# A change to a kernel

A Trainium2 kernel in raw Bass. Each change is traced through the code before it is run; then its result is given, and at the end why.

## The inputs

From the reference program:

~~~python
kernel_name = 'mk_prb_d2_jaxref_r8_11c064'
~~~

The reference program's inputs, by name, type and shape:

~~~text
L0_attn_h: float32 [4, 256, 256]
L0_attn_Wq_c: float32 [256, 64]
L0_attn_Wq_up: float32 [64, 2048]
L0_attn_Wk: float32 [256, 128]
L0_attn_Wv: float32 [256, 128]
L0_attn_W_comp: float32 [4096, 128]
L0_attn_q_norm_w: float32 [128]
L0_attn_k_norm_w: float32 [128]
L0_attn_sink: float32 [16]
L0_attn_Wg: float32 [4, 512, 256]
L0_attn_Wo: float32 [1024, 256]
L0_ffn_sw1: float32 [2, 256, 176]
L0_ffn_sb1: float32 [2, 176]
L0_ffn_sw2: float32 [2, 176, 256]
L0_ffn_sb2: float32 [2, 256]
L0_ffn_rw1: float32 [32, 256, 176]
L0_ffn_rb1: float32 [32, 176]
L0_ffn_rw2: float32 [32, 176, 256]
L0_ffn_rb2: float32 [32, 256]
L0_ffn_router_w: float32 [256, 32]
L0_ffn_router_b: float32 [32]
L1_attn_Wq: float32 [256, 256]
L1_attn_bq: float32 [256]
L1_attn_Wk: float32 [128, 256]
L1_attn_bk: float32 [128]
L1_attn_Wv: float32 [128, 256]
L1_attn_bv: float32 [128]
L1_attn_Wo: float32 [256, 256]
L1_attn_bo: float32 [256]
L1_attn_rand_matrix: float32 [8, 16]
L1_ffn_gate_kernel: float32 [256, 8]
L1_ffn_wi_0: float32 [8, 256, 256]
L1_ffn_wi_1: float32 [8, 256, 256]
L1_ffn_wo: float32 [8, 256, 256]
~~~

## The kernel

This version passes the check below. Parts that the changes do not touch are left out, as marked.

~~~python
from contextlib import ExitStack
import numpy as np
import concourse.bass as bass
from concourse import mybir
F32 = mybir.dt.float32
BF16 = mybir.dt.bfloat16
F16 = mybir.dt.float16
I32 = mybir.dt.int32
U32 = mybir.dt.uint32
ALU = mybir.AluOpType
ACT = mybir.ActivationFunctionType
AX = mybir.AxisListType.X
P = 128
B, S, HID = 4, 256, 256
T = B * S
NT = T // P
KC = HID // P
TPB = S // P
LN_EPS, RMS_EPS = 1e-5, 1e-6
H, D, QC, M, ROPE, WIN, CAP = 16, 128, 64, 16, 64, 64, 50.0
# ... lines 21 to 24 left out
NSR = P // NSUB
NWIN = S // NSR
NWK = WIN + NSR
NKEY = NWK + NB
NG = H // 4
# ... lines 30 to 35 left out
NT0 = T * K0 // P + E0 - 1
H1, D1, HKV, E1, K1, MI = 16, 16, 8, 8, 2, 256
R1 = 8
EW1 = KC * 2 * MI + KC * HID
NT1 = T * K1 // P + E1 - 1
NHK = H1 + HKV
NQK = NHK * D1 // P
HF1 = NHK * R1
HR1 = P // D1 * R1
VRN = HKV * D1 + E1
NBEAT1 = NT1 + 5
FIRST_STEP, LAST_STEP = -1, NT + 2
# ... lines 48 to 50 left out
NBEAT = NT0 + 4
# ... lines 52 to 58 left out
def constants():
    f = np.float32
    t = np.arange(S, dtype=f)[:, None]
    c = {}
    a0 = t * (f(1) / f(10000.0) ** (np.arange(0, ROPE, 2, dtype=f) / f(ROPE)))[None]
    a1 = t * (f(1) / f(10000.0) ** (np.arange(0, D1, 2, dtype=f) / f(D1)))[None]
    tile = lambda a: a.reshape(TPB, P, -1).transpose(1, 0, 2).reshape(P, -1)
    c["rope0"] = np.concatenate([tile(np.cos(a0)), tile(np.sin(a0))], 1)
# ... lines 67 to 73 stand in the diff
    end = np.arange(NB) * M + M - 1
    c["blocks"] = np.concatenate([np.where(end[None] < (r + i * NSR)[:, None], 0.0, -1e30) for i in range(NWIN)], 1)
    c["ident"] = np.eye(P)
    c["before"] = p[:, None] < p[None]
    c["iota"] = np.tile(np.arange(P)[None], (P, 1))
    c["tokens"] = np.arange(NT + 1)[None] * P + p[:, None] + 1
# ... lines 80 to 87 left out
    def wait(self):
        self.eng.wait_ge(self.sem, self.base + self.n)
    def link(self, ins):
        self(ins)
        self.wait()
def bc(ap, shape):
    return ap.to_broadcast(shape)
def build(nc, a, out):
    ctx = ExitStack()
    sb = lambda name, cols, dt=F32, rows=P: ctx.enter_context(nc.sbuf_tensor(name, [rows, cols], dt))
    sem = lambda name: ctx.enter_context(nc.semaphore(name))
    v3 = lambda ap, n: ap.rearrange("p (a b) -> p a b", a=n)
    with ctx:
# ... lines 101 to 103 left out
        sums1 = [nc.dram_tensor(f"expert_sums1_{i}", [T + P, HID], F32).ap() for i in range(2)]
        heads1 = nc.dram_tensor("heads1", [T, HID], F32).ap()
        RW = sb("expert_weights", 27648)
        X = sb("residual", NT * HID)
        XN = sb("normed", 2 * NT * HID)
        WC = sb("out_weights", H * HID)
        WQ = sb("q_up_weights", H * D)
        SW1 = sb("shared_w1", NSH * KC * DH)
        SW2 = sb("shared_w2", NSH * 2 * HID)
# ... lines 113 to 116 left out
        QCT = sb("qc_T", NT * P)
        KWIN = sb("keys", B * NWIN * NKEY)
        IDN = sb("ident", P)
# ... lines 120 to 128 left out
        ZERO = sb("zeros", ROW)
# ... lines 130 to 150 left out
        ps = [ctx.enter_context(nc.psum_tensor(f"bank{i}", [P, 512], F32)) for i in range(8)]
# ... lines 152 to 172 left out
        PBS = cut1(2 * NSUB * NG * NKEY)
        PB = PBS.rearrange("p (j g n) -> p j g n", j=2, g=NSUB * NG)
        QT = cut1(H * P)
        PTB = [cut1(4 * P) for _ in range(2)]
        VWS = cut1(2 * NWIN * D)
        VW = [VWS[:, i * NWIN * D:(i + 1) * NWIN * D] for i in range(2)]
        AO = cut1(H * P)
# ... lines 180 to 189 left out
        def route_room(layer):
            room, n = (PBS, NT * K0 * E0) if layer == 0 else (WC, NT * K1 * E1)
# ... lines 192 to 198 left out
        chosen, rank_ok, gates_sub, gates_exp, slots_ok = (sem("route_" + n) for n in ("chosen", "rank", "gates_sub", "gates_exp", "slots"))
# ... lines 200 to 226 left out
        def route_dve_slots(dve, st, E, K, bank, layer):
# ... lines 228 to 255 left out
            if layer == 0:
                nc.vector.tensor_reduce(gs3[:, :, K0:], pr, AX, ALU.add).then_inc(slots_ok, 1)
                dve.wait_ge(slots_ok, 1)
# ... lines 259 to 267 left out
        def map_dve_start(dve, st):
            slots = gs3[:, :, K0:]
            st.link(nc.vector.tensor_scalar(START[:, 3 * E0:], START[:, 0:E0], TOK[:, 0:1], None, ALU.is_lt))
            nc.vector.reduce_sum(GSUM[:, 0:1], START[:, 3 * E0:], AX).then_inc(exp_ok, 1)
# ... lines 272 to 283 left out
        def map_act(act, t):
# ... lines 285 to 287 left out
            nc.scalar.activation(mb[t % 2], mt[t % 2], ACT.Copy, scale=TOK[:, t:t + 1]).then_inc(map_c, 1)
# ... lines 289 to 295 left out
        def map_dve_end(dve):
# ... lines 297 to 301 left out
            nc.vector.tensor_scalar(TEX[0:1, :], ps[3][0:1, EXPPS:EXPPS + NT0], -1.0, None, ALU.add).then_inc(slots_ok, 1)
# ... lines 303 to 328 left out
        def layernorm_pool(pool, n, tiles):
            r = RSTD[:, tiles[0]:tiles[-1] + 1]
            pool.wait_ge(ln_stats, n)
            nc.gpsimd.tensor_scalar(r.unsqueeze(2), v3(MV[:, :], NT)[:, tiles[0]:tiles[-1] + 1, 1:2], LN_EPS, None,
# ... lines 333 to 343 stand in the diff
        SQ, ROT = TA[:, 0:H * D], TA[:, H * D:H * D + 4 * (H // 2) * HR]
        rw13 = v3(RW[:, 0:base], E1)
        wos3 = v3(WOS, H // 2)
        kwin = KWIN[:, :].rearrange("p (b i n) -> p b i n", b=B, i=NWIN)
# ... lines 348 to 351 left out
        ld_e1, ld_w1, ld_s1 = (sem(n) for n in ("ld_experts1", "ld_attn1", "ld_small1"))
# ... lines 353 to 363 left out
        added = [sem(f"sums_added{i}") for i in range(2)]
        sum_ld = [sem(f"sums_loaded{i}") for i in range(2)]
        SUMS = [YG[:, 0:NT * HID], SQ]
        TILES1 = (range(0, 4), range(4, NT - 1), range(NT - 1, NT))
        def wait(eng, s, n):
            if not isinstance(n, int) or n > 0:
                eng.wait_ge(s, n)
# ... lines 371 to 375 left out
        def load_values(sp, b, i):
# ... lines 377 to 380 left out
            lo = max(i - 2, 0) * NSR
            n = min(NWK, P - lo) if lo < P else 0
            if n:
                sp.dma_start(vw[0:n, i, :], VA[lo:lo + n, b * TPB * D:(b * TPB + 1) * D]).then_inc(vw_ld[b % 2], 16)
# ... lines 385 to 391 left out
        def up_queries(pe, t, k):
# ... lines 393 to 396 left out
            nc.tensor.matmul(ps[0][:, :], QCT[:, t * P:(t + 1) * P], wq3[:, k, :], start=True, stop=True).then_inc(q_ps, 1)
        def turn_queries(pe, t, k):
# ... lines 399 to 408 left out
            ins.then_inc(t_ps, 1)
# ... lines 410 to 428 left out
        def values(pe, t, s):
# ... lines 430 to 434 left out
            nc.tensor.matmul(ps[6][:, :], VW[b % 2][0:NKEY, i * D:(i + 1) * D], PTB[s % 2][0:NKEY, :], start=True, stop=True).then_inc(pv_ps, 1)
        def project(pe, t, k):
            if k == 0:
                pe.wait_ge(ao_sb, (t + 1) * NSUB)
                wait(pe, op_sb, t)
# ... lines 440 to 475 left out
        def take_queries(act, t, k):
            act.wait_ge(q_ps, t * NG + k + 1)
# ... lines 478 to 482 left out
            nc.scalar.activation(QB[t % 2][:, k * 512:(k + 1) * 512], ps[0][:, :], ACT.Copy).then_inc(q_ev, 1)
        def take_queries_T(act, t, k):
            act.wait_ge(t_ps, t * NG + k + 1)
            nc.scalar.activation(qt4[:, :, 4 * k:4 * k + 4, :].transpose([0, 2, 1, 3]),
                                 ps[0][:, :].rearrange("p (h s r) -> p h s r", h=4, s=NSUB), ACT.Copy).then_inc(t_sb, 1)
# ... lines 488 to 500 left out
        def probs_T(act, t, s):
# ... lines 502 to 504 left out
            nc.scalar.activation(PTB[s % 2][0:NKEY, :], ps[4][0:NKEY, :], ACT.Copy).then_inc(pt_sb, 1)
# ... lines 506 to 606 left out
        def take_out(dve, t):
            x = x3[:, t, :]
            dve.wait_ge(opg, t + 1)
            nc.vector.tensor_tensor(x, ps[7][:, 0:HID], x, ALU.add).then_inc(op_sb, 1)
        def add_sums(dve, hf):
            cols = slice(hf * NT * HID // 2, (hf + 1) * NT * HID // 2)
            for i in range(2):
                dve.wait_ge(sum_ld[i], 16)
                wait(dve, summed, 2 * hf + i)
                nc.vector.tensor_tensor(X[:, cols], X[:, cols], SUMS[i][:, cols], ALU.add).then_inc(summed, 1)
# ... lines 617 to 645 left out
        dve1 = sem("dve1")
# ... lines 647 to 689 left out
        def add_tile(pool, g):
            pool.wait_ge(y_sb, g + 1)
            if g >= 2:
                pool.wait_ge(added[g % 2], 16 * (g // 2))
            nc.gpsimd.indirect_dma_start(sums0[g % 2], bass.IndirectOffsetOnAxis(ap=MAP[:, g:g + 1], axis=0), yt0[g % 2], None,
                                         compute_op=ALU.add).then_inc(added[g % 2], 16)
# ... lines 696 to 701 left out
        SHARED_UP, SHARED_DOWN = (4, 5, 4, 5, 4, 0, 2, 0), (0, 1, 0, 2)
# ... lines 703 to 728 left out
        def expert_act(act, i):
            g = i
            if g < NT0:
# ... lines 732 to 734 left out
                nc.scalar.activation(xT0[g % NXT], ps[1][:, 0:HID], ACT.Copy).then_inc(xT_sb, 1)
# ... lines 736 to 744 left out
            if g >= 0:
                act.wait_ge(y_ps, g + 1)
                if g >= 2:
                    act.wait_ge(added[g % 2], 16 * (g // 2))
                act.wait_ge(gate_ok, g + 1)
                nc.scalar.activation(yt0[g % 2], ps[3][:, 0:HID], ACT.Copy, scale=GY[:, g:g + 1]).then_inc(y_sb, 1)
        def in_ring(tiles, length, r):
            return (tiles + length - 1 - r) // length * 16
# ... lines 753 to 758 left out
        def take_tokens(act, t):
            act.wait_ge(x1t_ps, t + 1)
            nc.scalar.activation(xnT3[:, :, t * P:(t + 1) * P], v3(ps[t % 2][:, 0:HID], KC), ACT.Copy).then_inc(x1t_sb, 1)
        HALF = NT // 2 * P
        WQK, WOT = v3(WR1[:, 0:KC * NQK * P], KC), v3(WR1[:, KC * NQK * P:KC * (NQK * P + HID)], KC)
        wvr3, va3 = v3(WVR, KC), v3(VA[:, :], NT)
        QCOS = [QT[:, 0:NQK * HALF], KWIN[:, NQK * HALF:2 * NQK * HALF]]
        QSIN = [WQ[:, 0:NQK * HALF], PBS[:, 0:NQK * HALF]]
        QSQ = [KWIN[:, 0:NQK * HALF], PBS[:, NQK * HALF:2 * NQK * HALF]]
        TURN = [AO[:, i * 2 * HF1:(i + 1) * 2 * HF1] for i in range(2)]
        WHOLE = [AO[:, (2 + i) * 2 * HF1:(3 + i) * 2 * HF1] for i in range(2)]
        SSN, RNT = AO[:, 8 * HF1:8 * HF1 + NT * NHK], AO[:, 8 * HF1 + NT * NHK:8 * HF1 + 2 * NT * NHK]
        U, OT = VWS[:, 0:NT * HF1], VWS[:, NT * HF1:NT * HF1 + TPB * HID]
        NPH = H1 * HKV * R1
        DIFF = [YG[:, i * NPH:(i + 1) * NPH] for i in range(2)]
        yt1 = [YG[:, 2 * NPH + i * HID:2 * NPH + (i + 1) * HID] for i in range(4)]
        VIN, PRD, VOUT = WC[:, 0:NT * HID], WC[:, NT * HID:NT * HID + H1 * D1 * HKV], QT
        xt1, xT1, hs1, hT1 = ([TA[:, (o + i) * HID:(o + i + 1) * HID] for i in range(n)] for o, n in ((0, 4), (4, 3), (7, 3), (10, 2)))
# ... lines 777 to 798 stand in the diff
                ins = nc.tensor.matmul(ps[QKB[c]][:, :], WQK[:, k, c * P:(c + 1) * P], xnT3[:, k, hf * HALF:(hf + 1) * HALF],
                                       start=(k == 0), stop=(k == KC - 1))
            ins.then_inc(qk_ps, 1)
        def square_qk(act, hf, c):
            act.wait_ge(qk_ps, hf * NQK + c + 1)
            nc.scalar.activation(QSQ[hf][:, c * HALF:(c + 1) * HALF], ps[QKB[c]][:, :], ACT.Square, bias=BQK[:, c:c + 1]).then_inc(qk_sq, 1)
        def rope_qk(dve, hf, c):
            dve.wait_ge(qk_sq, hf * NQK + c + 1)
            for i, room in enumerate((QCOS, QSIN)):
# ... lines 808 to 830 stand in the diff
                                       start=(k == 0), stop=(k == KC - 1))
            ins.then_inc(vr_ps, 1)
        def take_values(dve, st, i):
            tiles = VR_TILES[i]
            n = len(tiles)
            dve.wait_ge(vr_ps, tiles[-1] + 1)
            got = v3(ps[VRB[i]][:, 0:n * VRN], n)
            st(nc.vector.tensor_copy(v3(route_room(1)[2][:, 0:NT * E1], NT)[:, tiles[0]:tiles[-1] + 1, :], got[:, :, HKV * D1:]))
            nc.vector.tensor_tensor(va3[:, tiles[0]:tiles[-1] + 1, :], got[:, :, 0:HKV * D1],
                                    bc(BV.unsqueeze(1), [P, n, HKV * D1]), ALU.add).then_inc(vr_ok, 1)
        def map1_dve(dve, st):
# ... lines 842 to 847 left out
            mtg = v3(MTG1, NSL)
            st(nc.vector.tensor_tensor(mtg[:, :, 0:NT1].rearrange("p (t k) n -> p t k n", t=NT), MT1.rearrange("p (t k n) -> p t k n", t=NT, k=K1),
                                       bc(TOK[:, 0:NT].unsqueeze(2).unsqueeze(3), [P, NT, K1, NT1]), ALU.mult))
            st(nc.vector.tensor_tensor(mtg[:, :, NT1:], v3(MT1, NSL), bc(GATE[:, 0:NSL].unsqueeze(2), [P, NSL, NT1]), ALU.mult))
            st.wait()
# ... lines 853 to 867 stand in the diff
            dve.wait_ge(map_ps, NT + 1)
            m = ps[2][:, MAPC:MAPC + NT1]
            st(nc.vector.tensor_copy(GY1, ps[2][:, MAPC + NT1:MAPC + 2 * NT1]))
# ... lines 871 to 878 left out
        def add_tile1(pool, g):
            n = NT0 + g
            pool.wait_ge(y_sb, n + 1)
            pool.wait_ge(added[n % 2], 16 * (n // 2))
            nc.gpsimd.indirect_dma_start(sums1[n % 2], bass.IndirectOffsetOnAxis(ap=MAP[:, g:g + 1], axis=0), yt1[g % 4], None,
                                         compute_op=ALU.add).then_inc(added[n % 2], 16)
# ... lines 885 to 891 left out
        def expert1_pe(pe, i, e):
            g = i
            if g < NT1:
                n = NT0 + g
                pe.wait_ge(gathered[n % 4], 16 * (n // 4 + 1))
                if g == 0:
                    pe.wait_ge(map_ok, 2)
                pe.wait_ge(xT_sb, n)
                for k in range(KC):
                    ins = nc.tensor.transpose(ps[2][:, k * P:(k + 1) * P], xt1[g % 4][:, k * P:(k + 1) * P], IDN[:, :])
                ins.then_inc(xT_ps, 1)
            g = i - 2
            if 0 <= g < NT1:
                pe.wait_ge(xT_sb, NT0 + g + 1)
                if g < 2:
                    pe.wait_ge(qk_rp, 2 * (NQK + g + 1))
                wait(pe, h_sb, g - 1)
                w = rw13[:, bass.ds(e[g], 1), :]
                for k in range(KC):
                    ins = nc.tensor.matmul(ps[HB[g % 2]][:, :], xT1[g % 3][:, k * P:(k + 1) * P], w[:, 0, k * 2 * MI:(k + 1) * 2 * MI],
                                           start=(k == 0), stop=(k == KC - 1))
                ins.then_inc(h_ps, 1)
            g = i - 4
            if 0 <= g < NT1:
# ... lines 916 to 922 stand in the diff
            g = i - 5
            if g >= 0:
                pe.wait_ge(hT_sb, NT0 + g + 1)
                pe.wait_ge(y_sb, NT0 + g)
                w = rw13[:, bass.ds(e[g], 1), :]
                for k in range(KC):
                    ins = nc.tensor.matmul(ps[1][:, 0:HID], hT1[g % 2][:, k * P:(k + 1) * P],
                                           w[:, 0, 2 * KC * MI + k * HID:2 * KC * MI + (k + 1) * HID], start=(k == 0), stop=(k == KC - 1))
                ins.then_inc(y_ps, 1)
        def expert1_act(act, i):
            g = i
            if g < NT1:
                act.wait_ge(xT_ps, NT0 + g + 1)
                wait(act, h_ps, g - 2)
                nc.scalar.activation(xT1[g % 3], ps[2][:, 0:HID], ACT.Copy).then_inc(xT_sb, 1)
            g = i - 2
            if 0 <= g < NT1:
# ... lines 940 to 942 left out
                nc.scalar.activation(hs1[g % 3], ps[HB[g % 2]][:, 0:MI], ACT.Silu).then_inc(mid, 1)
            g = i - 4
            if 0 <= g < NT1:
# ... lines 946 to 948 left out
                nc.scalar.activation(hT1[g % 2], ps[4][:, 0:MI], ACT.Copy).then_inc(hT_sb, 1)
            g = i - 5
            if g >= 0:
                act.wait_ge(y_ps, NT0 + g + 1)
                if g >= 4:
                    act.wait_ge(added[(NT0 + g) % 2], 16 * ((NT0 + g) // 2 - 1))
                nc.scalar.activation(yt1[g % 4], ps[1][:, 0:HID], ACT.Copy, scale=GY1[:, g:g + 1]).then_inc(y_sb, 1)
        def middle(dve, g):
# ... lines 957 to 966 stand in the diff
            u = v3(U, NT * NHK)[:, t * NHK:(t + 1) * NHK, :]
            dve.wait_ge(u_ok, t // 2 + 1)
            nc.vector.tensor_tensor(DIFF[t % 2].rearrange("p (h k e) -> p h k e", h=H1, k=HKV),
                                    bc(u[:, 0:H1].unsqueeze(2), [P, H1, HKV, R1]),
                                    bc(u[:, H1:].unsqueeze(1), [P, H1, HKV, R1]), ALU.subtract).then_inc(apart, 1)
        def sines_of(act, t):
            act.wait_ge(apart, t + 1)
            nc.scalar.activation(DIFF[t % 2], DIFF[t % 2], ACT.Sin, scale=3.1415925).then_inc(sines, 1)
        def squares_of(act, t):
            act.wait_ge(sines, t + 1)
            nc.scalar.activation(DIFF[t % 2], DIFF[t % 2], ACT.Square).then_inc(squared, 1)
        def meet(dve, st, t, part):
            w = MEET.rearrange("p (h k) -> p h k", h=H1)
            prd = PRD.rearrange("p (h d k) -> p h d k", h=H1, d=D1)
            if part == 0:
                dve.wait_ge(squared, t + 1)
                st.link(nc.vector.tensor_reduce(w, DIFF[t % 2].rearrange("p (h k e) -> p h k e", h=H1, k=HKV), AX, ALU.add))
                st.link(nc.vector.tensor_scalar(w, w, -4.0 / D1, float(R1 * 2) / D1, ALU.mult, ALU.add))
            elif part == 1:
                st.link(nc.vector.tensor_tensor(prd, bc(w.unsqueeze(2), [P, H1, D1, HKV]),
                                                bc(va3[:, t, :].rearrange("p (d k) -> p d k", k=HKV).unsqueeze(1), [P, H1, D1, HKV]), ALU.mult))
            else:
# ... lines 989 to 994 stand in the diff
                    t = b * TPB + j
                    ins = nc.tensor.transpose(ps[0][:, (j * KC + k) * P:(j * KC + k + 1) * P], VIN[:, t * HID + k * P:t * HID + (k + 1) * P], IDN[:, :])
            ins.then_inc(oT_ps, 1)
        def take_heads(act, b):
            act.wait_ge(oT_ps, b + 1)
            wait(act, ao_ps, b)
            nc.scalar.activation(OT, ps[0][:, :], ACT.Copy).then_inc(oT_sb, 1)
        def project1(pe, b):
            pe.wait_ge(oT_sb, b + 1)
            wait(pe, ao_rd, b)
            for j in range(TPB):
                for k in range(KC):
                    ins = nc.tensor.matmul(ps[7][:, j * HID:(j + 1) * HID], OT[:, (j * KC + k) * P:(j * KC + k + 1) * P], WOT[:, k, :],
                                           start=(k == 0), stop=(k == KC - 1))
            ins.then_inc(ao_ps, 1)
        def take_project1(dve, b):
# ... lines 1011 to 1018 stand in the diff
                if k == 1:
                    for t in TILES1[0]:
# ... lines 1021 to 1027 left out
                values_router(pe, t)
            for c in range(NQK):
                queries_keys(pe, 0, c)
# ... lines 1031 to 1047 stand in the diff
                    e = experts1(pe, i)
                expert1_pe(pe, i, e)
                if i in PROJECT1_AFTER:
                    b = PROJECT1_AFTER[i]
# ... lines 1052 to 1059 stand in the diff
            for c in range(NQK):
# ... lines 1061 to 1076 stand in the diff
                if 1 <= t < NT:
                    if i % 3 == 2:
# ... lines 1079 to 1094 stand in the diff
            dve.wait_ge(op_sb, NT)
            layernorm_stats(dve, st, TILES1[2])
            for b in range(2):
                dve.wait_ge(vw_ld[b], 16 * N_VW * 2)
            take_values(dve, st, 0)
            layernorm_dve(dve, st, 4, TILES1[2])
            take_values(dve, st, 1)
# ... lines 1102 to 1147 stand in the diff
                else:
                    for b in range(B):
                        x, y = (z[:, b * TPB * HID:(b + 1) * TPB * HID] for z in (X[:, :], SUMS1[r]))
                        ins = nc.vector.tensor_tensor(x, x, y, ALU.add)
                        ins.then_inc(f_ok, 1)
            dve.wait_ge(f_ok, B)
            take_project1(dve, B - 1)
        with nc.Block() as block:
            @block.sync
            def _(sp):
# ... lines 1158 to 1163 left out
                sp.dma_start(SW2[0:DHR, :], a["shared_out"]).then_inc(ld_sh, 16)
# ... lines 1165 to 1168 left out
                sp.dma_start(KWR, a["L0_attn_k_norm_w"].partition_broadcast(NB * B)).then_inc(ld_aw, 16)
                sp.dma_start(SINK[:, 0:H], a["L0_attn_sink"].partition_broadcast(P)).then_inc(ld_aw, 16)
                sp.dma_start(WCP, a["w_comp"]).then_inc(ld_cp, 16)
                sp.dma_start(WQ[0:QC, :], a["L0_attn_Wq_up"]).then_inc(ld_ct, 16)
# ... lines 1173 to 1176 left out
                def load_expert1(e, k):
                    w = rw13[:, e, :]
                    for m, n in enumerate(("L1_ffn_wi_0", "L1_ffn_wi_1")):
                        sp.dma_start(w[:, (2 * k + m) * MI:(2 * k + m + 1) * MI], a[n][e, k * P:(k + 1) * P, :]).then_inc(ld_e1, 16)
                    sp.dma_start(w[:, 2 * KC * MI + k * HID:2 * KC * MI + (k + 1) * HID],
                                 a["L1_ffn_wo"][e, k * P:(k + 1) * P, :]).then_inc(ld_e1, 16)
# ... lines 1183 to 1190 stand in the diff
                    if i == 2:
                        sp.dma_start(WVR, a["v_router1"]).then_inc(ld_s1, 16)
                        sp.dma_start(ROPE1, a["table_rope1"]).then_inc(ld_s1, 16)
                def lay_sums1(i):
# ... lines 1195 to 1201 stand in the diff
                sp.wait_ge(zero_set, 1)
                for i in range(2):
                    sp.dma_start(sums0[i][0:T, :].rearrange("(c p) d -> p c d", p=P), bc(ZERO[:, 0:HID].unsqueeze(1), [P, NT, HID])).then_inc(zero0, 16)
                    sp.dma_start(sums0[i][T:, :], ZERO[:, 0:HID]).then_inc(zero0, 16)
                sp.dma_start(xn0[T:, :], ZERO[:, :]).then_inc(gs_st, 16)
                sp.wait_ge(slots_ok, 1)
                sp.dma_start(SLOTID, a["table_slots"]).then_inc(gs_st, 16)
                sp.dma_start(xn0[0:T, HID:].rearrange("(t p) d -> p t d", p=P), gs3).then_inc(gs_st, 16)
                e = {}
                sp.wait_ge(slots_ok, 2)
                for i in range(NBEAT):
# ... lines 1213 to 1233 left out
                    if i == 34:
                        sp.wait_ge(wf_ps, H // 2)
                        sp.dma_start(WR1[:, 0:KC * (NQK * P + HID)], a["attention1"]).then_inc(ld_w1, 16)
                    if i == 48:
                        sp.wait_ge(pv_ps, NWIN)
                    if 48 <= i < 49 + NWIN:
# ... lines 1240 to 1245 stand in the diff
                    sp.wait_ge(added[i], in_ring(NT0, 2, i))
# ... lines 1247 to 1252 stand in the diff
                for tiles in (range(NT - 1), range(NT - 1, NT)):
                    lo, hi = tiles[0], tiles[-1] + 1
                    sp.wait_ge(xn_ok, NT + hi)
                    sp.dma_start(xn1[lo * P:hi * P, :].rearrange("(t p) d -> p t d", p=P), xn3[:, lo:hi, :]).then_inc(x1_st, 16)
                for b in range(B):
                    for t in range(b * TPB, (b + 1) * TPB):
                        sp.wait_ge(o_ok, t + 1)
                        sp.dma_start(heads1[t * P:(t + 1) * P, :], VOUT[:, t * HID:(t + 1) * HID]).then_inc(hst, 16)
                    sp.wait_ge(hst, 16 * TPB * (b + 1))
                    for j in range(TPB):
                        t = b * TPB + j
# ... lines 1264 to 1269 stand in the diff
                    if b == B - 1:
                        sp.wait_ge(ao_rd, B)
                    sp.dma_start(rows[b], x3[:, b * TPB:(b + 1) * TPB, :]).then_inc(f_st, 16)
                sp.wait_ge(f_st, 16 * B)
            @block.gpsimd
            def _(pool):
# ... lines 1276 to 1299 left out
                nc.gpsimd.tensor_scalar(CM[0:NB * B, 1:2], CM[0:NB * B, 0:1], 1.0 / D, RMS_EPS, ALU.mult, ALU.add).then_inc(kvp, 1)
                pool.wait_ge(kvp, 2)
                nc.gpsimd.tensor_tensor(CM[0:NB * B, 2:3], CM[0:NB * B, 1:2], MHALF[0:NB * B, 0:1], ALU.pow).then_inc(crr, 1)
# ... lines 1303 to 1318 left out
                    gather_tile1(pool, g)
                for i in range(NBEAT1):
                    if i + 4 < NT1:
# ... lines 1322 to 1331 stand in the diff
                    act.wait_ge(xt_ps, t + 1)
                    nc.scalar.activation(xnT3[:, :, t * P:(t + 1) * P], v3(ps[t % 2][:, 0:HID], KC), ACT.Copy).then_inc(xt_sb, 1)
                act.wait_ge(ld_sh, 48)
                act.wait_ge(const_set, 3)
                def shared_relu(i):
                    hf, s, c = i // 4, i // 2 % 2, i % 2
# ... lines 1338 to 1342 left out
                def take_kv(i):
# ... lines 1344 to 1346 left out
                    nc.scalar.activation(va3[:, 2 * i:2 * i + 2, :], kv[:, :, D:2 * D], ACT.Copy).then_inc(kv_sb, 1)
# ... lines 1348 to 1352 left out
                act.dma_start(xn0[0:T, 0:HID].rearrange("(t p) d -> p t d", p=P), xn3).then_inc(x_st, 16)
                for n in range(2):
                    act.wait_ge(qc_ps, n + 1)
                    nc.scalar.activation(QCT[0:QC, n * 512:(n + 1) * 512], ps[4 + n][0:QC, :], ACT.Copy).then_inc(qc_sb, 1)
# ... lines 1357 to 1377 left out
            def _(dve):
# ... lines 1379 to 1430 left out
                nc.vector.scalar_tensor_tensor(out=ckn, in0=CKR[:, D:], scalar=1.0, in1=CKR[:, D:], op0=ALU.mult,
                                               op1=ALU.mult, accum_out=CM[0:NB * B, 0:1]).then_inc(css, 1)
                raw, nm0 = SINK[:, 16:16 + NG], SINK[:, 32:36]
                for h in range(4):
                    rows = slice(h * NSR, (h + 1) * NSR)
# ... lines 1436 to 1442 left out
                for hf in range(2):
                    dve.wait_ge(kt_ps, hf + 1)
# ... lines 1445 to 1467 left out
                for i in (4, 5):
                    gate_dve(dve, i)
                nc.vector.tensor_copy(GSUM[:, 0:1], SINK[:, 32:33]).then_inc(sink_ok, 1)
# ... lines 1471 to 1477 stand in the diff
            def _(pe):
                pe.wait_ge(ld_c, N_C)
                for t in range(NT):
# ... lines 1481 to 1494 left out
                def shared_up(i):
                    hf, s, c = i // 4, i // 2 % 2, i % 2
# ... lines 1497 to 1500 left out
                def shared_down(i):
                    for j in range(2):
                        t, bank = (2 * i + j) % (NT // 2), ps[SHARED_DOWN[i]][:, j * HID:(j + 1) * HID]
# ... lines 1504 to 1560 left out
                nc.tensor.transpose(ps[7][:, 0:B * NB], CKP[:, :], IDN[0:B * NB, 0:B * NB]).then_inc(kt_ps, 1)
# ... lines 1562 to 1575 left out
def arrange(x):
    f = np.float32
    c = {n: np.asarray(x[n]) for n in AS_THEY_ARE}
    rows = lambda w, n: w.reshape(n, P, -1).transpose(1, 0, 2).reshape(P, -1)
# ... lines 1580 to 1596 left out
    c["w_qc"] = rows(g("attn_Wq_c"), KC)
    c["fold_g"] = g("attn_Wg").reshape(H, D, KC, P).transpose(3, 0, 2, 1).reshape(P, -1)
    c["fold_o"] = rows(g("attn_Wo"), H // 2)
    h = lambda n: np.asarray(x["L1_" + n])
    by_dim = lambda w: w.reshape(HKV, D1, -1).transpose(1, 0, 2).reshape(HKV * D1, -1)
# ... lines 1602 to 1612 stand in the diff
               "L1_ffn_wi_0", "L1_ffn_wi_1", "L1_ffn_wo"]
def kernel(**inputs):
    import concourse.bacc as bacc
# ... lines 1616 to 1624 left out
~~~

## The check

Each version is built for the chip and then run in the instruction-level simulator with its race detector on. The run must end, and the outputs must be finite and agree with the reference within bounds. A version can fail by a data race, a semaphore race, a deadlock, NaN or inf, wrong values, a read of memory that it has not written, or a refusal by the build. The simulator fills memory that was never written with NaN and refuses most reads of bytes that still belong to an earlier tile.

## Change 1, to the kernel above

~~~diff
--- before.py
+++ after.py
@@ -67,7 +67,7 @@
     p = np.arange(P)
     turn_sign = np.where(p % D1 < D1 // 2, f(1), f(-1))[:, None]
     c["rope1"] = np.concatenate([np.cos(a1).T[p % (D1 // 2)], turn_sign * np.sin(a1).T[p % (D1 // 2)]], 1)
-    c["by_head"] = p[:, None] // D1 == np.arange(P // D1)[None]
+    c["by_head"] = np.pad(p[:, None] // D1 == np.arange(P // D1)[None], ((0, 0), (HR1 + (NQK - 1) * P // D1, HR1 - P // D1)))
     r, kk = p % NSR, np.arange(NWK)
     lag = [r[:, None] + v * NSR - kk[None] for v in range(3)]
     c["window"] = np.concatenate([(0 <= d) & (d < WIN) for d in lag], 1)
@@ -333,11 +333,10 @@
                                     ALU.add).then_inc(ln_var, 1)
             pool.wait_ge(ln_var, n)
             nc.gpsimd.tensor_tensor(r, r, MHALF[:, 0:len(tiles)], ALU.pow).then_inc(ln_rstd, 1)
-        RBD, BQK, BONES = SW2[:, 0:2 * HR1], SW2[:, 2 * HR1:2 * HR1 + NQK], SW2[:, 2 * HR1 + NQK:2 * HR1 + NQK + P // D1]
-        o2 = 2 * HR1 + NQK + P // D1
-        BV, BO = SW2[:, o2:o2 + P], SW2[:, o2 + P:o2 + P + HID]
-        WVR = SW2[:, o2 + P + HID:o2 + P + HID + KC * VRN]
-        RNORM = SW2[:, o2 + P + HID + KC * VRN:o2 + P + HID + KC * VRN + NT * NHK]
+        BQK, BV, BO = SW2[:, 0:NQK], SW2[:, NQK:NQK + P], SW2[:, NQK + P:NQK + P + HID]
+        o2 = NQK + P + HID
+        WVR, RNORM = SW2[:, o2:o2 + KC * VRN], SW2[:, o2 + KC * VRN:o2 + KC * VRN + NT * NHK]
+        RCOS, RSIN, BONES = QCT[:, 0:3 * HR1], QCT[:, 3 * HR1:6 * HR1], QCT[:, 6 * HR1:8 * HR1 + (NQK - 1) * P // D1]
         assert RNORM.shape[1] == NT * NHK
         ROPE1, MEET = SW1[:, 0:2 * S], SW1[:, 2 * S:2 * S + H1 * HKV]
         QB = [XN[:, (1 - j) * H * D:(2 - j) * H * D] for j in range(TPB)]
@@ -777,22 +776,25 @@
         NSL = NT * K1
         MA1 = WC[:, NT * HID:NT * HID + NSL * P]
         MT1, MTG1 = AO[:, 0:NSL * NT1], AO[:, NSL * NT1:3 * NSL * NT1]
+        MTGW = AO[:, NSL * NT1:3 * NSL * NT1 + P]
         MTILE1, MPOS1, GY1, GPAD = CM[:, 0:NSL], CM[:, NSL:2 * NSL], CM[:, 2 * NSL:2 * NSL + NT1], CM[:, 64:64 + NT1]
         MAP1, TEX1 = MAP[:, 0:NT1], TEX[0:1, 0:NT1]
         SUMS1 = [xn, xnT]
-        QKB, ANGB, VRB, HB = (3, 5, 0), (7, 1, 4, 6), (2, 4, 6), (3, 5)
+        NAK = HR1 + NHK
+        ANG, ANGK = [WQ[:, NQK * HALF:], KWIN[:, 2 * NQK * HALF:]], [QT[:, NQK * HALF:], PTB[0]]
+        QKB, ANGB, VRB, HB = (3, 5, 0), (4, 6, 0, 7), (2, 4, 6), (3, 5)
         VR_TILES = (range(0, 3), range(3, 6), range(6, NT))
         MAPC = 128
         x1_st, hst, hld = sem("normed1_stored"), sem("b_heads_stored"), [sem(f"b_heads_loaded{b}") for b in range(B)]
         sum1_ld, f_ok, f_st = [sem(f"sums1_loaded{i}") for i in range(2)], sem("f_combined"), sem("f_stored")
-        (qk_ps, qk_sq, qk_rp, vr_ps, vr_ok, an_ps, ssum, root, u_ok, apart, sines, squared, o_ok, oT_ps, oT_sb, ao_ps, ao_rd) = (
+        (qk_ps, qk_sq, qk_rp, vr_ps, vr_ok, ang_ps, at_sb, an_ps, ssum, root, u_ok, apart, sines, squared, o_ok, oT_ps, oT_sb, ao_ps, ao_rd) = (
             sem("b_" + n) for n in (
-                "qk_psum", "qk_squares", "qk_turned", "v_psum", "v_ready", "angles_psum", "square_sums", "roots", "turns",
+                "qk_psum", "qk_squares", "qk_turned", "v_psum", "v_ready", "angles_psum", "angles_sbuf", "anglesT_psum", "square_sums", "roots", "turns",
                 "differences", "sines", "sines_squared", "outs", "oT_psum", "oT_sbuf", "proj", "proj_read"))
         def queries_keys(pe, hf, c):
             i = hf * NQK + c
             if i == 0:
-                pe.wait_ge(ld_w1, 16)
+                pe.wait_ge(ld_w1, 16 * 3)
             wait(pe, qk_rp, 2 * (i - NQK + 1))
             pe.wait_ge(x1t_sb, NT // 2 * (hf + 1))
             for k in range(KC):
@@ -808,23 +810,36 @@
                 nc.vector.scalar_tensor_tensor(out=v3(room[hf][:, c * HALF:(c + 1) * HALF], 2), in0=v3(ps[QKB[c]][:, :], 2), scalar=BQK[:, c:c + 1],
                                                in1=bc(ROPE1[:, i * S:(i + 1) * S].unsqueeze(1), [P, 2, S]),
                                                op0=ALU.add, op1=ALU.mult).then_inc(qk_rp, 1)
-        def angles(pe, i):
-            hf, bank = i // 2, ps[ANGB[i]]
+        def angles(pe, hf):
             pe.wait_ge(qk_rp, 2 * NQK * (hf + 1))
+            wait(pe, at_sb, 2 * hf)
+            block = lambda room, c: room[hf][:, c * HALF:(c + 1) * HALF]
+            wide = lambda w, c: w[:, (1 - c % 2) * HR1:(1 - c % 2) * HR1 + P]
+            for c in range(2):
+                nc.tensor.matmul(ps[7][:, :], wide(RCOS, c), block(QCOS, c), start=(c == 0), stop=False)
+                ins = nc.tensor.matmul(ps[7][:, :], wide(RSIN, c), block(QSIN, c), start=False, stop=(c == 1))
+            ins.then_inc(ang_ps, 1)
+            nc.tensor.matmul(ps[1][:, :], wide(RCOS, 2), block(QCOS, 2), start=True, stop=False)
+            nc.tensor.matmul(ps[1][:, :], wide(RSIN, 2), block(QSIN, 2), start=False, stop=False)
+            for c in range(NQK):
+                lo = (NQK - 1 - c) * P // D1
+                ins = nc.tensor.matmul(ps[1][:, :], BONES[:, lo:lo + P], block(QSQ, c), start=False, stop=(c == NQK - 1))
+            ins.then_inc(ang_ps, 1)
+        def take_angles(act, hf):
+            for i, (bank, room, rows) in enumerate(((ps[7], ANG[hf], P), (ps[1], ANGK[hf], NAK))):
+                act.wait_ge(ang_ps, 2 * hf + i + 1)
+                nc.scalar.activation(room[0:rows, :], bank[0:rows, :], ACT.Copy).then_inc(at_sb, 1)
+        def turn_angles(pe, i):
+            pe.wait_ge(at_sb, 2 * (i // 2 + 1))
             for j in range(2):
-                lo = (2 * i + j) % (NT // 2) * P
-                for c in range(NQK):
-                    cols = slice(c * HALF + lo, c * HALF + lo + P)
-                    turn = bank[:, j * HF1 + c * HR1:j * HF1 + (c + 1) * HR1]
-                    nc.tensor.matmul(turn, QCOS[hf][:, cols], RBD[:, 0:HR1], start=True, stop=False)
-                    nc.tensor.matmul(turn, QSIN[hf][:, cols], RBD[:, HR1:2 * HR1], start=False, stop=True)
-                    n = P // D1
-                    ins = nc.tensor.matmul(bank[:, 2 * HF1 + j * NHK + c * n:2 * HF1 + j * NHK + (c + 1) * n], QSQ[hf][:, cols], BONES,
-                                           start=True, stop=True)
+                cols = slice((2 * i + j) % (NT // 2) * P, ((2 * i + j) % (NT // 2) + 1) * P)
+                lo = j * (P + NAK)
+                nc.tensor.transpose(ps[ANGB[i]][:, lo:lo + P], ANG[i // 2][:, cols], IDN[:, :])
+                ins = nc.tensor.transpose(ps[ANGB[i]][:, lo + P:lo + P + NAK], ANGK[i // 2][0:NAK, cols], IDN[0:NAK, 0:NAK])
             ins.then_inc(an_ps, 1)
         def values_router(pe, t):
             if t == 0:
-                pe.wait_ge(ld_s1, 16 * 6)
+                pe.wait_ge(ld_s1, 16 * 5)
             pe.wait_ge(x1t_sb, t + 1)
             for k in range(KC):
                 ins = nc.tensor.matmul(ps[VRB[t // 3]][:, t % 3 * VRN:(t % 3 + 1) * VRN], xnT3[:, k, t * P:(t + 1) * P], wvr3[:, k, :],
@@ -853,15 +868,15 @@
             nc.vector.tensor_tensor(v3(MA1, NSL), bc(IOTA[:, :].unsqueeze(1), [P, NSL, P]),
                                     bc(MPOS1.unsqueeze(2), [P, NSL, P]), ALU.is_equal).then_inc(map_a, 1)
         def map1_experts(dve, st):
-            ge = WHOLE[1][0:1, 0:NT1 * E1].rearrange("p (i e) -> p i e", i=NT1)
+            ge = AO[0:1, 1200:1200 + NT1 * E1].rearrange("p (i e) -> p i e", i=NT1)
             st.link(nc.vector.tensor_tensor(ge, bc(IOTA[0:1, 0:NT1].unsqueeze(2), [1, NT1, E1]),
                                             bc(START[0:1, 0:E1].unsqueeze(1), [1, NT1, E1]), ALU.is_ge))
-            st.link(nc.vector.reduce_sum(WHOLE[1][0:1, NT1 * E1:NT1 * E1 + NT1], ge, AX))
-            nc.vector.tensor_scalar(TEX1, WHOLE[1][0:1, NT1 * E1:NT1 * E1 + NT1], -1.0, None, ALU.add).then_inc(slots_ok, 1)
+            st.link(nc.vector.reduce_sum(AO[0:1, 1200 + NT1 * E1:1200 + NT1 * E1 + NT1], ge, AX))
+            nc.vector.tensor_scalar(TEX1, AO[0:1, 1200 + NT1 * E1:1200 + NT1 * E1 + NT1], -1.0, None, ALU.add).then_inc(slots_ok, 1)
         def map1_pe(pe):
             pe.wait_ge(map_a, NT + 1)
             for j in range(NSL):
-                ins = nc.tensor.matmul(ps[2][:, MAPC:MAPC + 2 * NT1], MA1[:, j * P:(j + 1) * P], MTG1[:, j * 2 * NT1:(j + 1) * 2 * NT1],
+                ins = nc.tensor.matmul(ps[2][:, MAPC:MAPC + P], MA1[:, j * P:(j + 1) * P], MTGW[:, j * 2 * NT1:j * 2 * NT1 + P],
                                        start=(j == 0), stop=(j == NSL - 1))
             ins.then_inc(map_ps, 1)
         def map1_dve_end(dve, st):
@@ -916,7 +931,7 @@
                 pe.wait_ge(h_sb, g + 1)
                 pe.wait_ge(hT_sb, NT0 + g)
                 if g == 0:
-                    pe.wait_ge(u_ok, 3)
+                    pe.wait_ge(u_ok, 1)
                 for k in range(KC):
                     ins = nc.tensor.transpose(ps[4][:, k * P:(k + 1) * P], hs1[g % 3][:, k * P:(k + 1) * P], IDN[:, :])
                 ins.then_inc(hT_ps, 1)
@@ -957,10 +972,33 @@
             if g < NT1:
                 dve.wait_ge(mid, g + 1)
                 nc.vector.tensor_tensor(hs1[g % 3], ps[HB[g % 2]][:, MI:2 * MI], hs1[g % 3], ALU.mult).then_inc(h_sb, 1)
+        def half_heads(hf):
+            return slice(hf * NT // 2 * NHK, (hf + 1) * NT // 2 * NHK)
+        def square_sums(dve, st, hf):
+            for i in (2 * hf, 2 * hf + 1):
+                dve.wait_ge(an_ps, i + 1)
+                got = v3(ps[ANGB[i]][:, 0:2 * (P + NAK)], 2)[:, :, HF1:]
+                ins = nc.vector.tensor_scalar(v3(SSN[:, i * 2 * NHK:(i + 1) * 2 * NHK], 2), got, 1e-12, None, ALU.max)
+                if i % 2 == 0:
+                    st(ins)
+            ins.then_inc(ssum, 1)
+        def roots(act, hf):
+            act.wait_ge(ssum, hf + 1)
+            nc.scalar.activation(RNORM[:, half_heads(hf)], SSN[:, half_heads(hf)], ACT.Sqrt).then_inc(root, 1)
+        def norms(dve, st, hf):
+            n, r, s = RNT[:, half_heads(hf)], RNORM[:, half_heads(hf)], SSN[:, half_heads(hf)]
+            st.wait()
+            dve.wait_ge(root, hf + 1)
+            st.link(nc.vector.reciprocal(r, r))
+            st.link(nc.vector.tensor_tensor(n, r, r, ALU.mult))
+            st.link(nc.vector.tensor_tensor(n, n, s, ALU.mult))
+            st.link(nc.vector.tensor_scalar(n, n, -0.5 / (2 * np.pi), 1.5 / (2 * np.pi), ALU.mult, ALU.add))
+            st.link(nc.vector.tensor_tensor(r, r, n, ALU.mult))
         def turns(dve, st, i):
             n = slice(i * 2 * NHK, (i + 1) * 2 * NHK)
-            st.link(nc.vector.tensor_tensor(v3(TURN[i % 2], 2 * NHK), v3(ps[ANGB[i]][:, 0:2 * HF1], 2 * NHK),
-                                            bc(RNORM[:, n].unsqueeze(2), [P, 2 * NHK, R1]), ALU.mult))
+            st.link(nc.vector.tensor_tensor(TURN[i % 2].rearrange("p (t n e) -> p t n e", t=2, n=NHK),
+                                            v3(ps[ANGB[i]][:, 0:2 * (P + NAK)], 2)[:, :, 0:HF1].rearrange("p t (n e) -> p t n e", n=NHK),
+                                            bc(v3(RNORM[:, n], 2).unsqueeze(3), [P, 2, NHK, R1]), ALU.mult))
             st.link(nc.vector.tensor_scalar(WHOLE[i % 2], TURN[i % 2], MAGIC, -MAGIC, ALU.add, ALU.add))
             nc.vector.tensor_tensor(U[:, i * 2 * HF1:(i + 1) * 2 * HF1], TURN[i % 2], WHOLE[i % 2], ALU.subtract).then_inc(u_ok, 1)
         def differences(dve, t):
@@ -989,6 +1027,7 @@
                 nc.vector.tensor_reduce(VOUT[:, t * HID:(t + 1) * HID].rearrange("p (h d) -> p h d", h=H1), prd, AX, ALU.add).then_inc(o_ok, 1)
         def turn_heads(pe, b):
             pe.wait_ge(hld[b], 16 * TPB)
+            pe.wait_ge(u_ok, NT // 2)
             wait(pe, oT_sb, b)
             for j in range(TPB):
                 for k in range(KC):
@@ -1011,8 +1050,7 @@
             dve.wait_ge(ao_ps, b + 1)
             x = X[:, b * TPB * HID:(b + 1) * TPB * HID]
             return nc.vector.tensor_tensor(x, ps[7][:, :], x, ALU.add).then_inc(ao_rd, 1)
-        PROJECT1_AFTER = {13: 0, 19: 1, 25: 2}
-        TAKE1_AFTER = {13: 0, 19: 1}
+        PROJECT1_AFTER = {13: 0, 19: 1}
         def layer1_pe(pe):
             for k in range(NG):
                 project(pe, NT - 1, k)
@@ -1031,17 +1069,19 @@
             rank_pe(pe, E1, ps[2], 1)
             queries_keys(pe, 1, 0)
             queries_keys(pe, 1, 1)
-            map1_pe(pe)
             pe.wait_ge(op_sb, NT)
             angles(pe, 0)
+            queries_keys(pe, 1, 2)
+            pe.wait_ge(vr_ok, 3)
+            turn_angles(pe, 0)
+            turn_angles(pe, 1)
+            map1_pe(pe)
             angles(pe, 1)
-            queries_keys(pe, 1, 2)
+            expert1_pe(pe, 0, {})
             pe.wait_ge(slots_ok, 3)
-            expert1_pe(pe, 0, {})
-            pe.wait_ge(vr_ok, 3)
-            angles(pe, 2)
             expert1_pe(pe, 1, {})
-            angles(pe, 3)
+            turn_angles(pe, 2)
+            turn_angles(pe, 3)
             pe.wait_ge(ld_e1, 16 * 3 * KC * E1)
             for i in range(2, NBEAT1):
                 if i % 4 == 2:
@@ -1052,8 +1092,9 @@
                     turn_heads(pe, b)
                 if i - 1 in PROJECT1_AFTER:
                     project1(pe, PROJECT1_AFTER[i - 1])
-            turn_heads(pe, B - 1)
-            project1(pe, B - 1)
+            for b in range(2, B):
+                turn_heads(pe, b)
+                project1(pe, b)
         def layer1_act(act):
             for t in range(NT):
                 take_tokens(act, t)
@@ -1061,16 +1102,20 @@
                 square_qk(act, 0, c)
             act.wait_ge(gates_sub, 2)
             nc.scalar.activation(GATE[:, 0:NSL], GATE[:, 0:NSL], ACT.Exp).then_inc(gates_exp, 1)
-            for c in range(NQK):
-                square_qk(act, 1, c)
+            square_qk(act, 1, 0)
+            square_qk(act, 1, 1)
+            take_angles(act, 0)
+            square_qk(act, 1, 2)
+            roots(act, 0)
+            take_angles(act, 1)
             expert1_act(act, 0)
             expert1_act(act, 1)
-            act.wait_ge(ssum, 1)
-            nc.scalar.activation(RNORM, SSN, ACT.Sqrt).then_inc(root, 1)
             sines_of(act, 0)
             squares_of(act, 0)
             for i in range(2, NBEAT1):
                 expert1_act(act, i)
+                if i == 4:
+                    roots(act, 1)
                 if i in PROJECT1_AFTER:
                     take_heads(act, PROJECT1_AFTER[i])
                 t = (i + 1) // 3
@@ -1079,16 +1124,19 @@
                         sines_of(act, t)
                     elif i % 3 == 0:
                         squares_of(act, t)
-            take_heads(act, B - 1)
+            for b in range(2, B):
+                take_heads(act, b)
         def layer1_dve(dve, st):
-            dve.wait_ge(op_sb, NT - 1)
-            dve.wait_ge(t_ps, NT * NG)
+            dve.wait_ge(op_sb, NT - 2)
             add_sums(dve, 0)
             dve.wait_ge(summed, 2)
             layernorm_stats(dve, st, TILES1[0])
+            take_out(dve, NT - 2)
+            dve.wait_ge(op_sb, NT - 1)
             add_sums(dve, 1)
             dve.wait_ge(summed, 4)
             layernorm_stats(dve, st, TILES1[1])
+            dve.wait_ge(t_ps, NT * NG)
             layernorm_dve(dve, st, 2, TILES1[0])
             layernorm_dve(dve, st, 3, TILES1[1])
             take_out(dve, NT - 1)
@@ -1102,46 +1150,39 @@
             take_values(dve, st, 2)
             st.wait()
             route_dve(dve, st, E1, K1, 1)
-            rope_qk(dve, 0, 0)
-            rope_qk(dve, 0, 1)
+            for c in range(NQK):
+                rope_qk(dve, 0, c)
             route_dve_slots(dve, st, E1, K1, ps[2], 1)
             map1_dve(dve, st)
             map1_experts(dve, st)
-            rope_qk(dve, 0, 2)
             rope_qk(dve, 1, 0)
             rope_qk(dve, 1, 1)
+            square_sums(dve, st, 0)
+            rope_qk(dve, 1, 2)
             map1_dve_end(dve, st)
-            rope_qk(dve, 1, 2)
-            for i in range(NT // 2):
-                dve.wait_ge(an_ps, i + 1)
-                ins = nc.vector.tensor_scalar(SSN[:, i * 2 * NHK:(i + 1) * 2 * NHK], ps[ANGB[i]][:, 2 * HF1:2 * HF1 + 2 * NHK], 1e-12, None, ALU.max)
-                if i < NT // 2 - 1:
-                    st(ins)
-            ins.then_inc(ssum, 1)
-            st.wait()
-            dve.wait_ge(root, 1)
-            st.link(nc.vector.reciprocal(RNORM, RNORM))
-            st.link(nc.vector.tensor_tensor(RNT, RNORM, RNORM, ALU.mult))
-            st.link(nc.vector.tensor_tensor(RNT, RNT, SSN, ALU.mult))
-            st.link(nc.vector.tensor_scalar(RNT, RNT, -0.5 / (2 * np.pi), 1.5 / (2 * np.pi), ALU.mult, ALU.add))
-            st.link(nc.vector.tensor_tensor(RNORM, RNORM, RNT, ALU.mult))
+            norms(dve, st, 0)
             turns(dve, st, 0)
             differences(dve, 0)
-            for i in range(1, NT // 2):
-                turns(dve, st, i)
+            turns(dve, st, 1)
             for t in range(NT):
                 if t + 1 < NT:
                     differences(dve, t + 1)
                 for part in range(3):
                     meet(dve, st, t, part)
+                    if (t, part) == (0, 1):
+                        square_sums(dve, st, 1)
                     middle(dve, 3 * t + part)
-                    if 3 * t + part in TAKE1_AFTER:
-                        take_project1(dve, TAKE1_AFTER[3 * t + part])
+                    if (t, part) == (1, 0):
+                        norms(dve, st, 1)
+                    if t == 1 and part > 0:
+                        turns(dve, st, part + 1)
+                    if 3 * t + part in PROJECT1_AFTER:
+                        take_project1(dve, PROJECT1_AFTER[3 * t + part])
             assert 3 * NT >= NT1
             take_project1(dve, 2)
             dve.wait_ge(ao_rd, 3)
             for i in range(2):
-                r = (NT0 + i) % 2
+                r = (NT0 + NT1 + i) % 2
                 dve.wait_ge(sum1_ld[r], 16)
                 if i == 0:
                     st.link(nc.vector.tensor_tensor(X[:, :], X[:, :], SUMS1[r], ALU.add))
@@ -1183,8 +1224,7 @@
                 def load_small1(i):
                     if i == 0:
                         sp.wait_ge(so_ps, NT // 2)
-                        sp.dma_start(SW2[:, 0:2 * HR1 + NQK], a["angles1"]).then_inc(ld_s1, 16)
-                        sp.dma_start(BONES, a["table_by_head"]).then_inc(ld_s1, 16)
+                        sp.dma_start(BQK, a["qk_bias1"]).then_inc(ld_s1, 16)
                     if i == 1:
                         sp.dma_start(BV, a["v_bias1"].partition_broadcast(P)).then_inc(ld_s1, 16)
                         sp.dma_start(BO, a["L1_attn_bo"].partition_broadcast(P)).then_inc(ld_s1, 16)
@@ -1195,7 +1235,7 @@
                     if i < 2:
                         row = (ZERO[:, 0:HID], BO)[i]
                         if i == 1:
-                            sp.wait_ge(ld_s1, 16 * 6)
+                            sp.wait_ge(ld_s1, 16 * 5)
                         sp.dma_start(sums1[i].rearrange("(c p) d -> p c d", p=P), bc(row.unsqueeze(1), [P, NT + 1, HID])).then_inc(init1, 16)
                     else:
                         sp.dma_start(xn1[T:, :], ZERO[:, 0:HID]).then_inc(init1, 16)
@@ -1240,6 +1280,10 @@
                         load_values(sp, 2, i - 48)
                     if i == 64:
                         sp.wait_ge(pv_ps, 2 * NWIN)
+                    if i == NBEAT - 4:
+                        sp.wait_ge(q_ps, NT * NG)
+                        sp.dma_start(QCT[:, 0:6 * HR1], a["angles1"]).then_inc(ld_w1, 16)
+                        sp.dma_start(BONES, a["table_by_head"]).then_inc(ld_w1, 16)
                     if 64 <= i < 65 + NWIN:
                         load_values(sp, 3, i - 64)
                 for i in range(2):
@@ -1247,6 +1291,8 @@
                     if i == 1:
                         sp.wait_ge(qss, NT)
                     sp.dma_start(v3(SUMS[i], NT), sums0[i][0:T, :].rearrange("(t p) d -> p t d", p=P)).then_inc(sum_ld[i], 16)
+                for i in range(2):
+                    sp.wait_ge(sum_ld[i], 16)
                 for e1 in range(5):
                     for k in range(KC):
                         load_expert1(e1, k)
@@ -1264,6 +1310,10 @@
                         hh = H1 // TPB
                         src = heads1[b * S:(b + 1) * S, j * hh * D1:(j + 1) * hh * D1].rearrange("(g l) (h d) -> h g l d", l=H1, d=D1)
                         sp.dma_start(VIN[:, t * HID:(t + 1) * HID].rearrange("p (l d) -> p l d", l=H1), src).then_inc(hld[b], 16)
+                for i in range(2):
+                    r = (NT0 + NT1 + i) % 2
+                    sp.wait_ge(added[r], in_ring(NT0 + NT1, 2, r))
+                    sp.dma_start(v3(SUMS1[r], NT), sums1[r][0:T, :].rearrange("(t p) d -> p t d", p=P)).then_inc(sum1_ld[r], 16)
                 rows = out.rearrange("b (j p) d -> b p j d", p=P)
                 for b in range(B):
                     sp.wait_ge(f_ok, b + 1)
@@ -1322,10 +1372,6 @@
                         gather_tile1(pool, i + 4)
                     if i >= 5:
                         add_tile1(pool, i - 5)
-                for i in range(2):
-                    pool.wait_ge(added[(NT0 + i) % 2], in_ring(NT0 + NT1, 2, (NT0 + i) % 2))
-                    nc.gpsimd.dma_start(v3(SUMS1[(NT0 + i) % 2], NT),
-                                        sums1[(NT0 + i) % 2][0:T, :].rearrange("(t p) d -> p t d", p=P)).then_inc(sum1_ld[(NT0 + i) % 2], 16)
             @block.scalar
             def _(act):
                 for t in range(NT):
@@ -1471,7 +1517,7 @@
                 dve.wait_ge(es_ok, 1)
                 st(nc.vector.tensor_copy(v3(SINK[:, 32:48], NSUB), bc(CM[:, 108:112].unsqueeze(1), [P, NSUB, NG])))
                 st.link(nc.vector.tensor_copy(v3(SINK[:, 48:64], NSUB), bc(CM[:, 104:108].unsqueeze(1), [P, NSUB, NG])))
-                for g in range(FIRST_STEP, LAST_STEP):
+                for g in range(FIRST_STEP, LAST_STEP - 1):
                     attention_dve(dve, st, g)
                 layer1_dve(dve, st)
             @block.tensor
@@ -1602,11 +1648,12 @@
     c["attention1"] = np.concatenate([rows(np.concatenate([h("attn_Wq"), h("attn_Wk")]).T, KC), rows(h("attn_Wo").T, KC)], 1)
     c["v_router1"] = rows(np.concatenate([by_dim(h("attn_Wv")).T, h("ffn_gate_kernel")], 1), KC)
     c["v_bias1"] = by_dim(h("attn_bv")[:, None])[:, 0]
-    an = np.zeros((P // D1, D1, 2, P // D1, R1), f)
+    an = np.zeros((P // D1, D1, 2, 3, P // D1, R1), f)
     for i in range(P // D1):
-        an[i, :, 0, i] = h("attn_rand_matrix").T
-        an[i, :, 1, i] = np.roll(h("attn_rand_matrix"), D1 // 2, 1).T
-    c["angles1"] = np.concatenate([an.reshape(P, -1), np.concatenate([h("attn_bq"), h("attn_bk")]).reshape(NQK, P).T], 1)
+        an[i, :, 0, 1, i] = h("attn_rand_matrix").T
+        an[i, :, 1, 1, i] = np.roll(h("attn_rand_matrix"), D1 // 2, 1).T
+    c["angles1"] = an.reshape(P, -1)
+    c["qk_bias1"] = np.concatenate([h("attn_bq"), h("attn_bk")]).reshape(NQK, P).T
     c["norm_w"] = np.stack([g("attn_q_norm_w"), g("attn_k_norm_w")], 1)
     return {k: np.ascontiguousarray(v, dtype=f) for k, v in c.items()}
 AS_THEY_ARE = ["L0_attn_h", "L0_attn_Wq_up", "L0_attn_k_norm_w", "L0_attn_sink", "L0_ffn_router_b", "L1_attn_bo",
~~~

### Trace

1. Hunks in order.
   - `by_head` padded.
   - SW2 views re-cut; RCOS, RSIN, BONES now in QCT.
   - MTGW, ANG, ANGK, ANGB=(4,6,0,7), semaphores ang_ps and at_sb; ld_w1 target 48.
   - `angles` becomes a wide product into banks 7 and 1, `take_angles` (ACT), `turn_angles` (PE transposes); ld_s1 target 5.
   - `map1_experts` scratch to AO[1200:]; `map1_pe` 128 columns wide.
   - Bank 4 guard becomes u_ok 1.
   - Roots and norms split by half; `turns` takes strided PSUM.
   - `turn_heads` waits u_ok 4; PROJECT1_AFTER loses 25.
   - PE, ACT, DVE orders changed; take_out(NT-2) moved; DVE attention loop one step shorter.
   - SP: loads of angles1 and by_head, sum_ld waits, final sums loads taken from Pool.
   - `arrange`: an widened, qk_bias1 split off.

2. Sizes: NT=8, HALF=512, NHK=24, NQK=3, HR1=64, HF1=192, NAK=88, NT1=23, NSL=16. by_head has 8 columns, padded 80 left and 56 right: 144. BONES is QCT[:,384:528], 144 wide. `an` reshapes to 2*3*64=384 = 6*HR1. QCT has 1024 columns, so these fit.

3. Is the product placed right? `wide`, c=0, takes 64:192 of a strip whose nonzero block is 64:128, so rows 0-63; c=1 takes 0:128, rows 64-127; c=2 as c=0 in bank 1, rows 0-63. BONES is nonzero at 80-87; lo=16, 8, 0 puts sums on rows 64-71, 72-79, 80-87. After transposing, a token row holds 128+64 angles, then 24 sums, matching `[:, :, 0:HF1]` and `[:, :, HF1:]`. Two tiles need 432 of 512 columns. Values agree.

4. Accumulation. Bank 7 opens with `start=(c == 0)`; bank 1 opens with one start=True and every later matmul is start=False over the same 128x512. The Trainium skill says a starting matmul clears bits for its bank and quadrants; each bank has one group open, so none is lost.

5. Room for ANG. WQ has 2048 columns, 1536: leaves 512. KWIN size rests on left-out constants; with S=256, M=16 and 32-row windows it is 4*8*112=3584, leaving 512. QT[:,1536:] is 512; PTB[0] is 512. ANGK is written and read only on rows 0:88. VOUT aliases QT: does a head output reach ANGK[0] too early? VOUT t=6,7 follow `square_sums(0)`, which waits an_ps 2, after the transposes read it.

6. QCT reload. Reader: `up_queries`, incrementing q_ps 4 per tile, 32 in all. SP does `sp.wait_ge(q_ps, NT * NG)` first. Can this block values for batch 3 at i=64..72? It stands at i=NBEAT-4=NT0. K0 and E0 are left out, so NT0 cannot be formed; no printed line puts it below 73. ld_w1 gets three DMAs and the only visible wait asks for the full 48.

7. ld_s1: BQK, BV, BO, WVR, ROPE1 make five; both waits say 16*5. ACT reads BQK after qk_ps, which follows `values_router(pe, 0)` on PE.

8. PSUM banks.
   - Bank 7: angles(0) follows op_sb 8; angles(1) waits at_sb 2; turn_angles(3) waits at_sb 4.
   - Bank 1: token copies are closed by x1t_sb 8 in `queries_keys(1, 0)`; expert outputs start after at_sb 4.
   - Banks 4, 6: `take_values` readers closed by vr_ok 3.
   - Bank 0: turn_angles(2) follows angles(1), which waits qk_rp 12, so rope(1,2) has read it. `turn_heads` then waits u_ok 4, so turns(2) on bank 0 and turns(3) on bank 7 are read before heads and projection overwrite them.
   - Bank 4 for expert transposes: u_ok 1 means turns(0) is done, and square_sums(0) precedes it on DVE.

9. `map1_pe` over-read. j=15 reads AO columns 368+690=1058 to 1186; MTG1 ends at 1104. Are 1104-1185 written? They hold the last tile's layer 0 attention output, ordered to PE by ao_sb; extra output columns 174-255 of bank 2 are never used by the map. The scratch move to 1200 keeps DVE's partition-0 writes clear. WHOLE and TURN overwrite AO only after `dve.wait_ge(map_ps, NT + 1)`. SSN at 1536 is apart from 1200-1407. No hazard.

10. Deadlock around the start. PE: qk(1,0), qk(1,1), angles 0 (qk_rp 6), qk(1,2), turn 0,1, map, angles 1, expert 0, expert 1, turn 2,3. ACT: squares (1,0),(1,1), take 0, square (1,2), roots 0, take 1. DVE: rope hf0, map, rope (1,0),(1,1), sums 0 (an_ps 2), rope (1,2), map end. angles 0 needs only hf0 ropes. sums 0 needs take 0, which needs angles 0. rope (1,2) needs square (1,2), after take 0. roots 0 needs ssum 1 before rope (1,2). angles 1 comes after rope (1,2). Acyclic.

11. Later beats. square_sums(1) at (0,1) waits an_ps 4, issued before PE waits ld_e1. ACT roots(1) after beat 4 needs ssum 2; beat 4 needs h_sb 1, given by middle(0). DVE norms(1) follows middle(3), mid 4, from ACT beat 5; ACT beat 5 sines(2) needs apart 3, already made at the start of t=1. turns(3) comes at middle 5; turn_heads(0) is at beat 13. differences(4) needs u_ok 3, ready.

12. The tail. PE does heads and project for b=2 then 3; project1(3) waits ao_rd 3 from take_project1(2). ACT take_heads(3) waits ao_ps 3. SP issues all hld before waiting on `added`, so PE is not held. DVE waits sum1_ld after take_project1(2), and take_project1(3) after f_ok. The sums go into xn and xnT, whose readers precede the finished expert adds. Loads and reads use the same (NT0+NT1+i)%2. No cycle.

13. Shortened attention loop. The body of `attention_dve` is left out; step g=9 cannot be read. The old wait op_sb NT-1 directly after it fits its holding take_out(6), which is now explicit. add_sums(0) touches tiles 0-3 only; tile 6 is added before `dve.wait_ge(op_sb, NT - 1)` and add_sums(1). PE project(7) waits op_sb 7, after layer 0's experts are issued as far as printed. t_ps guards XN and still precedes `layernorm_dve`; the stats helper is left out.

14. Norm data. roots writes RNORM half; norms waits root hf+1, then links each step. turns(0),(1) use columns 0-95, half 0; turns(2),(3) half 1. TURN reuse stays on DVE in linked order. The view [P,2,24,8] has as many dimensions as the existing DIFF operands. Transposes with IDN[0:88,0:88] give [128,88]; legal.

15. Weighing: no fault found. The riskiest new accesses are the reuse of banks 0 and 7, closed by `pe.wait_ge(u_ok, NT // 2)`, and MTGW's over-read, closed by the move to 1200. What stays open is the left-out attention step and NT0. A pass is forecast.

Verdict before the run: it passes the check (chance of passing: 79 in 100).

### Result

The version passed the check. It also gave the right result on a Trainium2 chip.

## Why change 1 passed

A near version failed with a data race:

~~~text
RaceCondition: Single-core race (core 0)
READ(expert_weights) without proper synchronization with prior op WRITE(expert_weights) which is DVE instruction #671, but this READ is only synchronized with DVE instructions through #670.
Prior Instruction I-5441 : DVE TensorTensor out=[dt.float32@expert_weights_set+22144:[[27648, 1], [1, 184]]] in=[dt.float32@iota_set:[[128, 1], [1, 23], [0, 8]], dt.float32@starts_set:[[128, 1], [0, 23], [1, 8]]] op=AluOpType.is_ge  update:S[dve1]++1
[cut]
~~~

From that version to this one:

~~~diff
--- before.py
+++ after.py
@@ -869,9 +869,9 @@
                                     bc(MPOS1.unsqueeze(2), [P, NSL, P]), ALU.is_equal).then_inc(map_a, 1)
         def map1_experts(dve, st):
-            ge = WHOLE[1][0:1, 0:NT1 * E1].rearrange("p (i e) -> p i e", i=NT1)
+            ge = AO[0:1, 1200:1200 + NT1 * E1].rearrange("p (i e) -> p i e", i=NT1)
             st.link(nc.vector.tensor_tensor(ge, bc(IOTA[0:1, 0:NT1].unsqueeze(2), [1, NT1, E1]),
                                             bc(START[0:1, 0:E1].unsqueeze(1), [1, NT1, E1]), ALU.is_ge))
-            st.link(nc.vector.reduce_sum(WHOLE[1][0:1, NT1 * E1:NT1 * E1 + NT1], ge, AX))
-            nc.vector.tensor_scalar(TEX1, WHOLE[1][0:1, NT1 * E1:NT1 * E1 + NT1], -1.0, None, ALU.add).then_inc(slots_ok, 1)
+            st.link(nc.vector.reduce_sum(AO[0:1, 1200 + NT1 * E1:1200 + NT1 * E1 + NT1], ge, AX))
+            nc.vector.tensor_scalar(TEX1, AO[0:1, 1200 + NT1 * E1:1200 + NT1 * E1 + NT1], -1.0, None, ALU.add).then_inc(slots_ok, 1)
         def map1_pe(pe):
             pe.wait_ge(map_a, NT + 1)
~~~

The tight place is the widened map product. `MTGW[:, j * 2 * NT1:j * 2 * NT1 + P]` reads 128 columns per step though only 46 are that step's own map data. At j=15 it covers AO columns 368+690=1058 to 1185, past the end of `MTG1` at 1104. PE orders this read only by `pe.wait_ge(map_a, NT + 1)`, while `map1_experts`, next on DVE, writes AO scratch with no wait for the product.

In the near version the scratch was `WHOLE[1][0:1, 0:NT1 * E1]`, AO columns 1152 to 1335. The message names that write, the `is_ge` of 1x184 into `expert_weights`. The reader is cut; likely it is the j=15 matmul, the only one reaching 1152 (j=14 ends at 1139). Being synchronised only through DVE #670 fits the `map_a` wait.

Here the scratch starts at `AO[0:1, 1200:...` and ends at 1406, beyond the read and below SSN at 1536. Later TURN and WHOLE writes follow `dve.wait_ge(map_ps, NT + 1)`. The rule comes from the message: a read needs ordering against a write to the same bytes, even though, by the code, the shared columns feed only output columns the map never uses.

The trace in hindsight. The forecast was right. Step 9 decided it: it counted the read to 1186, the scratch from 1200, and named the move as what keeps the writes clear, which is the fault of the near version. Step 6 rested on left-out constants for NT0, step 5 on an assumed 32-row window, and step 13 on the unprinted body of `attention_dve`; the pass settles these for the simulator, and the correct chip result agrees.

To carry over. When a matmul operand is widened past its real data, recount the last trip's full column range and compare it with every scratch write that the reader's wait does not cover, even if the extra output is discarded.
